# A change to a kernel

A Trainium2 kernel in raw Bass. Each change is traced through the code before it is run; then its result is given, and at the end why.

## The inputs

From the reference program:

~~~python
kernel_name = 'mk_decoder_postln_d1_seqx_r4_22a964'
~~~

The reference program's inputs, by name, type and shape:

~~~text
x: float32 [32, 256, 256]
ctx_1024: float32 [32, 120, 256]
L0_attn_latent_w: float32 [256, 72]
L0_attn_latent_b: float32 [72]
L0_attn_Wd_w: float32 [16, 256, 72]
L0_attn_Wd_b: float32 [16, 72]
L0_attn_out_w: float32 [1152, 256]
L0_attn_out_b: float32 [256]
L0_xattn_Wq: float32 [256, 16, 64]
L0_xattn_Wk: float32 [256, 16, 64]
L0_xattn_Wv: float32 [256, 16, 64]
L0_xattn_Wo: float32 [16, 64, 256]
L0_ffn_gate_w: float32 [16, 256]
L0_ffn_Wg: float32 [16, 512, 256]
L0_ffn_Wu: float32 [16, 512, 256]
L0_ffn_Wd: float32 [16, 256, 512]
L0_ffn_Ws_g: float32 [512, 256]
L0_ffn_Ws_u: float32 [512, 256]
L0_ffn_Ws_d: float32 [256, 512]
~~~

## The kernel

This version passes the check below. Parts that the changes do not touch are left out, as marked.

~~~python
from collections import namedtuple
from contextlib import ExitStack
import numpy as np
import concourse.bass as bass
from concourse import mybir
F32 = mybir.dt.float32
F32R = mybir.dt.float32r
U32 = mybir.dt.uint32
ALU = mybir.AluOpType
ACT = mybir.ActivationFunctionType
AXIS = mybir.AxisListType
P = 128
B, T, C = 32, 256, 256
H, L = 16, 72
S, DH = 120, 64
E, F = 16, 512
CAP = int(T * 2.0 / E)
KC = C // P
TT = T // P
NP = H // 2
SEQS = 4
# ... lines 22 to 36 left out
Later = namedtuple("Later", "own base")
def need(eng, sem, count):
    if not isinstance(count, int) or count > 0:
        if isinstance(sem, Later):
            eng.wait_ge(sem.own, sem.base + count)
        else:
            eng.wait_ge(sem, count)
def need_alone(eng, sem, count, spare):
    need(eng, sem, count)
    if not isinstance(count, int) or count > 0:
        eng.sem_inc(spare, 1)
def upto(J, g, per=1, more=0):
    return J * (BODY * per) + (per * (g + 1) + more)
def upto_seq(J, b, per=1, more=0):
    return J * (SEQS * per) + (per * (b + 1) + more)
def upto_pair(J, pr, per=1, more=0):
    return J * (SEQS // 2 * per) + (per * (pr + 1) + more)
def upto_two(J, b, per=1, more=0):
# ... lines 55 to 63 left out
def over_bodies(eng, body, first, end, after, begin=0):
    for J in range(begin, first):
# ... lines 66 to 69 left out
    for J in range(end, after):
        body(J)
def three(pe, out, stat_hi, stat_lo, mov_hi, mov_lo, start, stop):
    pe.matmul(out, stat_hi, mov_hi, start=start, stop=False, skip_group_check=True)
    pe.matmul(out, stat_hi, mov_lo, start=False, stop=False, skip_group_check=True)
    return pe.matmul(out, stat_lo, mov_hi, start=False, stop=stop, skip_group_check=True)
def two(pe, out, stat_hi, stat_lo, mov_hi, mov_lo, start, stop):
    pe.matmul(out, stat_hi, mov_hi, start=start, stop=False, skip_group_check=True)
    rows = slice(0, AT + REST)
    return pe.matmul(out, stat_lo[rows], mov_lo[rows], start=False, stop=stop, skip_group_check=True)
Engines = namedtuple("Engines", "sync gpsimd tensor scalar vector")
class Alloc:
# ... lines 82 to 85 left out
    def sb(self, name, shape, dt=F32):
        return self.ctx.enter_context(self.nc.sbuf_tensor(f"{self.tag}_{name}", shape, dt))
    def split(self, name, shape):
        return self.sb(name + "_hi", shape, F32R), self.sb(name + "_lo", shape, F32R)
    def sem(self, name):
        self.sems.append(self.nc.alloc_semaphore(name=f"{self.tag}_{name}"))
        return self.sems[-1]
# ... lines 93 to 95 left out
def f32(ap):
    return ap.bitcast(F32)
QT = H * L // P
DIRECT = 6
# ... lines 100 to 104 left out
GROUPS = B // 2
def upto_slot(J, g, per=1, more=0):
    return J * (SA_BODY * per) + (per * (g + 1) + more)
def upto_group(J, c, per=1, more=0):
    return J * (SA_GROUPS * per) + (per * (c + 1) + more)
def upto_row(J, c, i, per=1, more=0):
    return J * (2 * SA_GROUPS * per) + (per * (2 * c + i + 1) + more)
def upto_tile(J, t, per=1, more=0):
# ... lines 113 to 115 left out
def group_exists(J, c):
    return not isinstance(J, int) or 0 <= SA_GROUPS * J + c < GROUPS
# ... lines 118 to 125 left out
def moves(piece):
    _, first, end, _ = piece
# ... lines 128 to 136 left out
class CrossAhead:
    def __init__(self, al, first):
# ... lines 139 to 144 left out
        with ExitStack() as lent:
            self.w = {n: tuple(lent.enter_context(al.nc.sbuf_tensor(f"cross_{n}_{part}", self.shapes[n], F32R)) for part in ("hi", "lo"))
# ... lines 147 to 154 left out
def self_attention(nc, al, bank, ident, cross, d):
    x_hi, x_lo = al.split("xT", [P, 2, KC, 2, T])
# ... lines 157 to 159 left out
    kvT_a, kvT_b = al.sb("kvT_a", [P, 2, 2, T], F32R), al.sb("kvT_b", [P, 2, 2, T], F32R)
    wd_hi, wd_lo = al.split("wd", [P, KC, H * L])
    lw_hi, lw_lo = al.split("lw", [P, KC, P])
    xT_raw = al.sb("xT_raw", [P, KC, 2, T])
# ... lines 164 to 171 left out
    with ExitStack() as first:
        first.enter_context(nc.sbuf_tensor("sa_between", [P, (RING + 4) * 2 * 3 * P - 2 * KC * DIRECT * P], F32))
        wh_hi, wh_lo = (first.enter_context(nc.sbuf_tensor(f"sa_wh_{n}", [P, KC, DIRECT * P], F32R)) for n in ("hi", "lo"))
# ... lines 175 to 178 left out
        first.enter_context(nc.sbuf_tensor("sa_below", [P, 4 * RING * T + 2 * TT * C - used], F32))
# ... lines 180 to 187 left out
    obias, half = al.sb("obias", [P, C]), al.sb("half", [P, TT])
    stats, meanvar = al.sb("stats", [P, 2, TT, 6]), al.sb("meanvar", [P, 2, TT, 2])
    var_eps, rstd = al.sb("var_eps", [P, 2, TT]), al.sb("rstd", [P, 2, TT])
    Q, SC, TR, PV, O = bank[0], bank[1:3], bank[3:5], bank[5], bank[6:8]
    HEAD = Q, O[1], *TR, O[0], PV
    def first_body(J):
        return isinstance(J, int) and J == 0
    def heads_at(J, m):
        n = HEAD_SLOT.index(m) if first_body(J) and m in HEAD_SLOT else None
        return [(h, h // 2, h % 2) for h in (2 * n, 2 * n + 1)] if n is not None else []
    def skipped(J, t, h):
        return first_body(J) and t < QT and h < DIRECT
    def kv_bank(J, c):
# ... lines 201 to 207 stand in the diff
    x1_out, o_mm, o_read = cross.x1_out, cross.o_mm, cross.o_read
    q_in = [al.sem(f"q_in{i}") for i in range(2)]
    wh_in, head_mm, head_hi, head_lo, head_dup = (
        [al.sem(f"wh_in{n}") for n in range(DIRECT // 2)], al.sem("head_mm"), al.sem("head_hi"), al.sem("head_lo"), al.sem("head_dup"))
    xhi_done, xlo_done, xres_done = al.sem("xhi_done"), al.sem("xlo_done"), al.sem("xres_done")
    kvT_mm, kvT_done, kvTa_done, kvTb_done = al.sem("kvT_mm"), al.sem("kvT_done"), al.sem("kvTa_done"), al.sem("kvTb_done")
# ... lines 214 to 223 left out
    def wd_part(n):
        return slice(n * H * L // WD_PARTS, (n + 1) * H * L // WD_PARTS)
    def wh_part(n):
        return slice(n * 2 * P, (n + 1) * 2 * P)
    KV_MM, KV_TR = 0, 1
    Q_SLOT, Q_SLOT_FIRST = (2, 3, 5, 6, 8, 9, 11, 12, 14), (None, None, None, 6, 8, 10, 12, 13, 14)
# ... lines 230 to 237 stand in the diff
    X1_LATE, READ_LAST = 2 * GROUP + 7, 2 * GROUP - 2
    READ, STATS, RSTD, X1 = (LAST + OL + 1, LAST + OL + 2), (GROUP + 14, 2 * GROUP + 2), (GROUP + 15, 2 * GROUP + 3), (2 * GROUP + 2, 2 * GROUP + 5)
# ... lines 240 to 246 stand in the diff
    def ow_pair(p):
        return ow[:, :, 2 * p * C:2 * (p + 1) * C], ow_raw[:, p % OW_RING]
    def staged(J, m, behind):
        at = J * SA_BODY + m - STAGE_FROM - behind if isinstance(J, int) else -1
# ... lines 251 to 256 left out
    def due(J, m, at):
        return [((m - at[i]) // GROUP, i) for i in range(2) if (m - at[i]) % GROUP == 0 and group_exists(J, (m - at[i]) // GROUP)]
    def sync(sp):
        def load_wd(n):
            sp.dma_start(wd_raw[:, :, wd_part(n)], d["wd"].rearrange("(k p) n -> p k n", p=P)[:, :, wd_part(n)]).then_inc(wd_in[n], 16)
# ... lines 262 to 290 stand in the diff
                sp.dma_start(cross.x_raw[:, i], d["x1"][i].rearrange("(t p) c -> p t c", p=P)).then_inc(cross.x_in[i], 16)
                sp.dma_start(cross.cT_raw[:, :, i], d["ctxT"][i].rearrange("(k p) s -> p k s", p=P)).then_inc(cross.c_in, 16)
        def load_split(n, halves, landed):
            for h in halves:
                sp.dma_start(f32(cross.flat(n)[h]), d["cw"][n, h]).then_inc(landed, 16)
        def load_weights(m):
            if m == WV_IN:
                sp.wait_ge(cross.st_out, 32 * W_PIECES * len(CROSS))
                sp.wait_ge(q_mm, QT * GROUPS)
                load_split(0, (0, 1), cross.wv_in)
            if m == WK_IN:
                sp.wait_ge(q_in[0], moved(0, GROUPS * QT - 2))
                sp.wait_ge(q_in[1], moved(0, GROUPS * QT - 1))
# ... lines 304 to 314 left out
        def slot(J, m):
# ... lines 316 to 319 left out
            for k, n, j in staged(J, m, -4):
# ... lines 321 to 324 left out
                cols = slice(j * W_COLS, (j + 1) * W_COLS)
                raw = d[n][:, cols] if n == "wo" else d[n].rearrange("(k p) n -> p k n", p=P)[:, j * W_COLS // (H * DH), j * W_COLS % (H * DH):][:, 0:W_COLS]
                sp.dma_start(cross.st_raw[:, k % 2], raw).then_inc(cross.raw_in, 16)
            for k, n, j in staged(J, m, 2):
                need(sp, sthi_done, k + 1)
                need(sp, stlo_done, k + 1)
                for h, part in enumerate((cross.st_hi, cross.st_lo)):
                    sp.dma_start(d["cw"][CROSS.index(n), h][:, j * W_COLS:(j + 1) * W_COLS], f32(part[:])).then_inc(cross.st_out, 16)
            c, u = m // GROUP, m % GROUP
            t = tile_at(J, m)
            if t is not None and group_exists(J, c):
# ... lines 336 to 338 left out
                for h, lo, end, row in pieces(j):
# ... lines 340 to 342 left out
                    landed = q_in[t % 2]
                    sp.dma_start(f32(q[lo:end, r, hh]), f32(q_tile[row:row + n, t % 2])).then_inc(landed, 16)
                    if end > REST:
                        at = max(lo, REST)
                        sp.dma_start(f32(q[L + at - REST:L + end - REST, r, hh, 0]),
                                     f32(q_tile[row + at - lo:row + n, t % 2, 0])).then_inc(landed, 16)
                    if lo < REST:
                        to = min(end, REST)
                        sp.dma_start(f32(q[AT + lo:AT + to, r, hh, 1]), f32(q_tile[row:row + to - lo, t % 2, 0])).then_inc(landed, 16)
            if u == X_NEXT and group_exists(J, c + 1):
                need(sp, xlo_done, upto_row(J, c, 1))
                load_xT(J, c + 1)
            if first_body(J):
                for p, at in OW_LOAD.items():
                    if m == at:
                        sp.wait_ge(ow_done, p - OW_RING + 1)
                        load_ow(p)
            for c, i in due(J, m, RES_IN):
                need(sp, o_read, upto_row(J, c, i - 2))
                sp.dma_start(x_res[:, i], d["x"][J * (2 * SA_GROUPS) + (2 * c + i)].rearrange("(t p) c -> p t c", p=P)).then_inc(res_in[i], 16)
            for c, i in due(J, m, x1_at(J, m)):
                need(sp, x1_done, upto_row(J, c, i, TT))
# ... lines 365 to 384 stand in the diff
        def slot(J, m):
            for h, r, hh in heads_at(J, m):
                pool.wait_ge(head_hi, h + 1)
# ... lines 388 to 406 left out
            if u == KV_MM and group_exists(J, c):
                need(pool, p_done, upto_slot(J, m - IL, 2))
                need_alone(pool, kvTa_done, upto_group(J, c), spare_pool)
                pool.tensor_scalar(kvT_b[0:L, c], f32(kvT_a[0:L, c]), 1.0, 1.0, ALU.mult, ALU.mult).then_inc(kvTb_done, 1)
                need(pool, kvTb_done, upto_group(J, c, 2, -1))
                pool.tensor_tensor(kvT_b[AT:AT + REST, c], kvT[0:REST], f32(kvT_b[0:REST, c]), ALU.subtract).then_inc(kvTb_done, 1)
                need(pool, kvTb_done, upto_group(J, c, 2))
            if u in X_SPLIT and group_exists(J, c + 1):
                split_x(J, c + 1, X_SPLIT.index(u))
            for c, i in due(J, m, x1_at(J, m)):
# ... lines 417 to 419 left out
                    pool.tensor_scalar(x1[:, i, t], res[:, i, t], meanvar[:, i, t, 0:1], rstd[:, i, t:t + 1],
                                       ALU.subtract, ALU.mult).then_inc(x1_done, 1)
                if x1_at(J, m)[i] == X1_LATE:
# ... lines 423 to 429 stand in the diff
                need(pool, xres_done, upto_row(J, c, i, TT))
            for c, i in due(J, m, RSTD):
                need(pool, ve_done, upto_row(J, c, i))
# ... lines 433 to 443 stand in the diff
                r, k = p % RING, c % 2
                if g % GROUP == 0:
                    need(pe, kvTa_done, upto_group(J, c))
                    need(pe, kvTb_done, upto_group(J, c, 2))
                if first_body(J) and c == 0 and i == 0 and p < DIRECT // 2:
                    pe.wait_ge(head_lo, 2 * p + 2)
                    pe.wait_ge(head_dup, 2 * p + 2)
                elif i == 0:
                    for t in (c * QT + p, c * QT + p + 1):
                        need(pe, q_in[t % 2], moved(J, t))
                for hh in range(2):
                    need(pe, s_read, upto_slot(J, g - 1, 4, 2 * hh - 2))
                    for t in range(TT):
                        tk, keys = slice(t * P, t * P + P), slice(0, (t + 1) * P)
                        mm = two(pe, SC[hh][:, t * T:t * T + (t + 1) * P], q[:, r, hh, 0, i, tk], q[:, r, hh, 1, i, tk],
# ... lines 459 to 479 stand in the diff
                w = slice(j * P, j * P + P)
                if first_body(J) and t in SPLIT_BEFORE:
                    pe.wait_ge(w_lo, SPLIT_BEFORE[t])
                if j == 0 and kv_bank(J, c) is Q:
                    need(pe, kv_done, upto_group(J, c))
                elif first_body(J) and t == DIRECT // 2:
# ... lines 486 to 488 left out
                for k in range(KC):
                    mm = three(pe, Q[:], wd_hi[:, k, w], wd_lo[:, k, w], x_hi[:, c, k], x_lo[:, c, k], k == 0, k == KC - 1)
                mm.then_inc(q_mm, 1)
            g = m - PL
            if slot_exists(J, g):
# ... lines 494 to 499 left out
                three(pe, out, kv_hi[:, k, i, 0], kv_lo[:, k, i, 0], pT_hi[:, r, :, 0:T], pT_lo[:, r, :, 0:T], True, False)
                three(pe, out[:, :, P:T], kv_hi[:, k, i, 1], kv_lo[:, k, i, 1], pT_hi[:, r, :, T:3 * P],
                      pT_lo[:, r, :, T:3 * P], False, True).then_inc(pv_mm, 1)
            g = m - TL
            if slot_exists(J, g):
                r = g % RING
                for hh in range(2):
                    need(pe, p_done, upto_slot(J, g, 2, hh - 1))
                    need(pe, pTlo_done, upto_slot(J, g - 1, 2, hh - 1))
                    for n in range(3):
# ... lines 510 to 515 stand in the diff
                        mm = pe.transpose(kv_bank(J, c)[:, i * T + t * P:i * T + t * P + P], kvT[:, i, t * P:t * P + P], ident[:])
                mm.then_inc(kv_tr, 1)
            g = m - OL
            if slot_exists(J, g):
# ... lines 520 to 522 left out
                if first_body(J) and c == 0 and i == 0:
                    pe.wait_ge(ow_done, p + 1)
                if p == 0:
                    need(pe, o_read, upto_row(J, c, i - 2))
                for hh in range(2):
                    w = slice((2 * p + hh) * C, (2 * p + hh + 1) * C)
                    for t in range(TT):
                        tk = slice(t * P, t * P + P)
# ... lines 531 to 534 left out
    def scalar(act):
        def split_weight(k):
            name, n = SPLITS[k]
            if name == "lw":
                act.wait_ge(lw_in, 16)
                act.activation(lw_hi[:], lw_raw[:], ACT.Copy).then_inc(w_hi, 1)
            elif name == "wh":
                act.wait_ge(wh_in[n], 16)
                act.activation(wh_hi[:, :, wh_part(n)], wh_raw[:, :, wh_part(n)], ACT.Copy).then_inc(w_hi, 1)
            else:
                act.wait_ge(wd_in[n], 16)
                act.activation(wd_hi[:, :, wd_part(n)], wd_raw[:, :, wd_part(n)], ACT.Copy).then_inc(w_hi, 1)
        def split_ow(p):
            part, raw = ow_pair(p)
            act.wait_ge(ow_in[p % OW_RING], 32 * (p // OW_RING + 1))
            act.activation(part, raw, ACT.Copy).then_inc(owhi_done, 1)
        def split_x(J, c, i):
            need(act, xT_in, upto_group(J, c, 32))
            need(act, q_mm, upto_tile(J, (c - 1) * QT - 1))
            act.activation(x_hi[:, c % 2, :, i], xT_raw[:, :, i], ACT.Copy).then_inc(xhi_done, 1)
# ... lines 555 to 563 stand in the diff
            if u == KV_MM and group_exists(J, c):
                need(act, kvT_mm, upto_group(J, c))
                need(act, kv_tr, upto_group(J, c - 1))
                need(act, kvTa_done, upto_group(J, c - 1))
                need(act, kvTb_done, upto_group(J, c - 1, 2))
                act.activation(kvT[:].rearrange("p i t -> p (i t)"), kv_bank(J, c)[:], ACT.Identity, bias=lbias[:, 0:1]).then_inc(kvT_done, 1)
                need(act, s_mm, upto_slot(J, (c - 1) * GROUP - 1, 2))
                act.activation(kvT_a[:, c].rearrange("p i t -> p (i t)"), kv_bank(J, c)[:], ACT.Identity, bias=lbias[:, 0:1]).then_inc(kvT_done, 1)
            for h, r, hh in heads_at(J, m):
                act.wait_ge(head_mm, h + 1)
                act.activation(q[:, r, hh, 0].rearrange("p i t -> p (i t)"), HEAD[h][:], ACT.Identity,
                               bias=hbias[:, h:h + 1]).then_inc(head_hi, 1)
            t = tile_at(J, m)
            if t is not None and group_exists(J, c):
# ... lines 578 to 583 left out
            if slot_exists(J, g):
                r = g % RING
                need(act, pv_mm, upto_slot(J, g))
                if first_body(J) and g == 0:
                    act.wait_ge(w_lo, len(SPLITS))
# ... lines 589 to 591 left out
            if slot_exists(J, g):
                r = g % 2
                for hh in range(2):
# ... lines 595 to 597 left out
                    act.activation(pT_hi[:, r, hh], TR[hh][:, 0:3 * P], ACT.Copy).then_inc(pThi_done, 1)
            if u == KV_TR and group_exists(J, c):
                need(act, kv_tr, upto_group(J, c))
                need(act, pv_mm, upto_slot(J, (c - 1) * GROUP - 1))
                act.activation(kv_hi[:, c].rearrange("p i t l -> p (i t l)"), kv_bank(J, c)[:], ACT.Copy).then_inc(kvhi_done, 1)
            g = m - SL
            if slot_exists(J, g):
                r = g % RING
                for hh in range(2):
                    for t in range(TT):
                        n = 2 * hh + t
                        need(act, s_read, upto_slot(J, g, 4, n - 3))
                        cols = slice(0, P) if t == 0 else slice(P, 3 * P)
                        act.activation(prob[:, r, hh, cols], prob[:, r, hh, cols], ACT.Exp, bias=shift[:, r, n:n + 1],
                                       scale=-1.0, accum_out=total[:, r, n:n + 1]).then_inc(exp_done, 1)
            if u in X_SPLIT and group_exists(J, c + 1):
                split_x(J, c + 1, X_SPLIT.index(u))
            if first_body(J):
                for k, at in SPLIT_SLOT.items():
                    if m == at:
                        split_weight(k)
                if m in OW_HI:
                    split_ow(OW_HI.index(m))
# ... lines 621 to 626 left out
    def vector(dve):
        def split_weight(k):
            name, n = SPLITS[k]
            hi, lo, raw, cols = {"lw": (lw_hi, lw_lo, lw_raw, slice(None)), "wh": (wh_hi, wh_lo, wh_raw, n is not None and wh_part(n)),
                                 "wd": (wd_hi, wd_lo, wd_raw, n is not None and wd_part(n))}[name]
            dve.wait_ge(w_hi, k + 1)
            dve.tensor_tensor(lo[:, :, cols], raw[:, :, cols], f32(hi[:, :, cols]), ALU.subtract).then_inc(w_lo, 1)
        def split_ow(p):
            part, raw = ow_pair(p)
            dve.wait_ge(owhi_done, p + 1)
            dve.scalar_tensor_tensor(out=part, in0=f32(part), scalar=minus_low[:, 0:1], in1=raw,
                                     op0=ALU.mult, op1=ALU.add).then_inc(ow_done, 1)
        def split_first_x(i):
            dve.wait_ge(xhi_done, i + 1)
            dve.tensor_tensor(x_lo[:, 0, :, i], xT_raw[:, :, i], f32(x_hi[:, 0, :, i]), ALU.subtract).then_inc(xlo_done, 1)
        dve.sem_inc(qlo_done, DIRECT // 2)
        split_first_x(0)
# ... lines 644 to 651 stand in the diff
            if slot_exists(J, g):
                r = g % RING
                need(dve, p_tr, upto_slot(J, g - RING, 2))
                for hh in range(2):
                    need_alone(dve, s_mm, upto_slot(J, g, 2, hh - 1), spare_dve)
                    for t in range(TT):
                        n = 2 * hh + t
                        cols = slice(0, P) if t == 0 else slice(P, 3 * P)
                        dve.tensor_tensor_reduce(
# ... lines 661 to 672 stand in the diff
                                         op0=ALU.add, op1=ALU.subtract).then_inc(head_lo, 1)
            t = tile_at(J, m)
            if t is not None and group_exists(J, c):
# ... lines 676 to 680 left out
            if u == KV_MM and group_exists(J, c):
# ... lines 682 to 691 left out
            if slot_exists(J, g):
                r = g % 2
                for hh in range(2):
                    need(dve, pThi_done, upto_slot(J, g, 2, hh - 1))
                    dve.tensor_tensor(pT_lo[:, r, hh], TR[hh][:, 0:3 * P], f32(pT_hi[:, r, hh]),
                                      ALU.subtract).then_inc(pTlo_done, 1)
            if u == KV_TR and group_exists(J, c):
                need(dve, kvhi_done, upto_group(J, c))
                dve.tensor_tensor(kv_lo[:, c].rearrange("p i t l -> p (i t l)"), kv_bank(J, c)[:],
# ... lines 701 to 707 left out
            for c, i in due(J, m, STATS):
# ... lines 709 to 712 left out
                for t in range(TT):
                    dve.bn_aggr(meanvar[:, i, t], stats[:, i, t]).then_inc(mv_done, 1)
                need(dve, mv_done, upto_row(J, c, i, TT))
# ... lines 716 to 722 stand in the diff
            for k, n, j in staged(J, m, 1):
                need(dve, sthi_done, k + 1)
# ... lines 725 to 731 stand in the diff
            "kv_done": Later(kv_done, GROUPS), "qlo_done": Later(qlo_done, QT * GROUPS), "ylo_done": Later(ylo_done, B * NP),
            "inv_done": Later(inv_done, B * NP), "st_done": Later(st_done, B * TT), "mv_done": Later(mv_done, B * TT),
            "ve_done": Later(ve_done, B), "rstd_done": Later(rstd_done, B), "xres_done": Later(xres_done, B * TT), "x1_done": Later(x1_done, B * TT)}
    return Engines(sync, gpsimd, tensor, scalar, vector), done
def cross_attention(nc, al, bank, ident, weight_of, token_of, first, cross, d):
# ... lines 737 to 741 left out
    xT_hi, xT_lo = al.split("xT", [P, 2, KC, T])
# ... lines 743 to 761 left out
    value, index = al.sb("value", [SEQS * E, CAP]), al.sb("index", [SEQS * E, CAP], U32)
# ... lines 763 to 768 left out
    XT, M, QK, SC, TR, CX, O = *bank[0:3], bank[3:5], *bank[5:8]
# ... lines 770 to 777 left out
    const, gate_in, gatehi_done, gate_done = al.sem("const"), al.sem("gate_in"), al.sem("gatehi_done"), al.sem("gate_done")
    x_in, c_in, res_in = cross.x_in, cross.c_in, al.sem("res_in")
# ... lines 780 to 797 left out
    QL, SL, IL, TL, CL, OL = 2, 4, 5, 6, 8, 10
# ... lines 799 to 812 left out
    def sync(sp):
        def slot(J, m):
# ... lines 815 to 821 left out
            if m % NP == 0:
# ... lines 823 to 827 left out
                if isinstance(J, int) and J == 0 and i == 2:
                    for k in range(2):
                        sp.wait_ge(cross.x1_out[k], 16 * GROUPS)
# ... lines 831 to 837 left out
                if seq_exists(J, i - 2):
                    need(sp, o_read, upto_seq(J, i - 3))
                    sp.dma_start(x_res[:], d["x1"][J * SEQS + (i - 2)].rearrange("(t p) c -> p t c", p=P)).then_inc(res_in, 16)
# ... lines 841 to 848 left out
    def gpsimd(pool):
        def first_values():
            pool.wait_ge(cross.o_mm, B * NP)
            pool.memset(half[:], -0.5).then_inc(const, 1)
# ... lines 853 to 855 left out
            for n, t in enumerate(zeros):
                pool.wait_ge(const, n + 1)
                pool.memset(f32(t), 0.0).then_inc(const, 1)
            pool.wait_ge(const, 13)
            for q in range(SEQS):
                pool.iota(first_token[:, q], pattern=[[T * SEQS, BODIES]], base=T * q, channel_multiplier=0,
# ... lines 862 to 899 left out
    def tensor(pe):
        first_use = {1: ((cross.wv_in, 32),), QL: ((cross.wkq_in, 64),), QL + 1: ((vlo_done, 1),), SL: ((const, 5),),
                     SL + 1: ((vlo_done, 2),), CL: ((const, 7), (cross.o_read, B)), OL: ((cross.wo_in, 32),), SL + NP: ((const, 11),),
                     CL + NP: ((const, 13),), GATE: ((gate_done, 1),)}
        def slot(J, m):
            if isinstance(J, int) and J == 0 and m in first_use:
                for sem, count in first_use[m]:
# ... lines 907 to 915 left out
            if u is not None:
# ... lines 917 to 920 left out
                pe.transpose(INDEX_T, index_f[:], ident[0:SEQS * E, 0:SEQS * E]).then_inc(iv_tr, 1)
# ... lines 922 to 961 left out
            if step_exists(J, g):
# ... lines 963 to 966 left out
                Q, K = qk_bank(J, g)[:, 0:T], qk_bank(J, g)[:, T:T + 2 * S]
# ... lines 968 to 1011 left out
            if m % NP == GATE % NP and seq_exists(J, (m - GATE) // NP):
# ... lines 1013 to 1015 left out
                for k in range(KC):
                    both = gate[:, k].rearrange("p h e -> p (h e)")
                    for h in range(2):
                        mm = pe.matmul(GATE_T, both, x2T[:, h, k], start=k == 0 and h == 0, stop=k == KC - 1 and h == 1,
                                       skip_group_check=True)
# ... lines 1021 to 1038 left out
    def scalar(act):
        def slot(J, m):
# ... lines 1041 to 1086 left out
            if step_exists(J, g):
# ... lines 1088 to 1090 left out
                act.activation(pT_hi[:, r].rearrange("s h t -> s (h t)"), TR[0:S, :], ACT.Copy).then_inc(pThi_done, 1)
# ... lines 1092 to 1128 left out
    def vector(dve):
        def slot(J, m):
# ... lines 1131 to 1245 left out
            for n in range(ROUNDS):
                u = group_at(J, m, ROUND_AT[n])
                if u is not None:
# ... lines 1249 to 1254 left out
                    dve.max_index(index[:, at], value[:, at], left[:]).then_inc(found, 1)
# ... lines 1256 to 1259 left out
            if u is not None:
                need(dve, found, (J + (u + 1)) * ROUNDS)
                dve.tensor_copy(index_f[:], index[:]).then_inc(as_float, 1)
# ... lines 1263 to 1284 left out
CHUNK = 512
# ... lines 1286 to 1327 left out
class FirstExpert:
    def __init__(self, al):
        with ExitStack() as lent:
            self.raw = lent.enter_context(al.nc.sbuf_tensor("first_w_raw", [P, N_W], F32))
            self.hi, self.lo = (lent.enter_context(al.nc.sbuf_tensor(f"first_w_{n}", [P, N_W], F32R)) for n in ("hi", "lo"))
            self.x_raw = lent.enter_context(al.nc.sbuf_tensor("first_x_raw", [P, 2, TILES, C], F32))
            self.next_raw = lent.enter_context(al.nc.sbuf_tensor("next_w_raw", [P, N_W], F32))
            lent.enter_context(al.nc.sbuf_tensor("first_between", [P, 2 * N_W], F32))
# ... lines 1336 to 1346 left out
        self.w_hi, self.w_lo = [first.hi, first.next_hi], [first.lo, first.next_lo]
# ... lines 1348 to 1359 left out
def experts(al, bank, ident, weight_of, token_of, ahead, first, done, d):
    w_raw, w_hi, w_lo, w_in, whi_done, wlo_done = (
# ... lines 1362 to 1364 left out
    x_hi, x_lo = al.split("x", [P, 2, KC, CHUNK])
# ... lines 1366 to 1371 left out
    xhi_done, xlo_done = done["qhi_done"], done["ylo_done"]
    tokens_done, to_tokens_done, x_tr = done["x1_done"], done["xres_done"], done["s_mm"]
    spare_pool, spare_act, spare_dve = (first.spare[n] for n in ("pool", "act", "dve"))
    g_mm, u_mm, gelu_done, hid_done = done["pv_mm"], al.sem("u_mm"), done["yhi_done"], al.sem("hid_done")
    hhi_done, hlo_done = al.sem("hhi_done"), al.sem("hlo_done")
    d_mm, act_out, dve_out = done["p_tr"], al.sem("act_out"), al.sem("dve_out")
# ... lines 1378 to 1388 left out
    const, shared_lo = done["const"], al.sem("shared_lo")
    sx_in = done["res_in"]
    y_out = [al.sem(f"y_out{i}") for i in range(2)]
    res_in = done["xT_in"]
# ... lines 1393 to 1398 left out
    def starts(J, b, n=0):
        return isinstance(J, int) and 2 * J + b == n
    def n_of(J, n, per=1, more=0):
# ... lines 1402 to 1430 left out
    def sync(sp):
# ... lines 1432 to 1452 left out
        def shared_body(J):
            for i in range(2):
# ... lines 1455 to 1457 left out
                if two_exists(J, i - 2):
# ... lines 1459 to 1462 left out
                    sp.dma_start(x_res[:], d["acc"][J * 2 + (i - 2)].rearrange("(t p) c -> p t c", p=P)).then_inc(res_in.own, 16)
# ... lines 1464 to 1475 left out
    def gpsimd(pool):
# ... lines 1477 to 1522 left out
        def shared():
            pool.memset(half[:], -0.5).then_inc(const.own, 1)
# ... lines 1525 to 1527 left out
    def tensor(pe):
        def split_done(J, n, part):
            e, _ = of_chunk(J, n)
# ... lines 1531 to 1646 left out
    def scalar(act):
        def split(J, e, part):
# ... lines 1649 to 1653 left out
            act.activation(w_hi[e][:, at], w_raw[e][:, at], ACT.Copy).then_inc(whi_done, 1)
# ... lines 1655 to 1681 left out
        def rows(J, n):
            if exists(J, n):
# ... lines 1684 to 1688 left out
                ins.then_inc(xhi_done.own, 1)
# ... lines 1690 to 1724 left out
    def vector(dve):
        def split(J, e, part):
            at = PARTS[part]
            need(dve, whi_done, split_by(J, e, part))
            dve.tensor_tensor(w_lo[e][:, at], w_raw[e][:, at], f32(w_hi[e][:, at]), ALU.subtract).then_inc(wlo_done, 1)
# ... lines 1730 to 1757 left out
        def rows(J, n):
            if exists(J, n):
                i = n % 2
                need(dve, xhi_done, n_of(J, n))
                for k in range(KC):
                    ins = dve.tensor_tensor(x_lo[:, i, k], xt_bank(J, n)[k][:], f32(x_hi[:, i, k]), ALU.subtract)
                ins.then_inc(xlo_done.own, 1)
        def evict(J, n):
            if exists(J, n):
                i, (_, c) = n % 2, of_chunk(J, n)
# ... lines 1768 to 1776 left out
        def shared_body(J):
            for m in range(2):
                b = m - SNL
                if two_exists(J, b):
                    need(dve, sd_mm, upto_two(J, b))
                    need(dve, res_in, J * 32 + 16 * (b + 1))
# ... lines 1783 to 1822 left out
def program(nc, d):
    with ExitStack() as ctx:
        al = Alloc(nc, ctx, "all")
        bank = [ctx.enter_context(nc.psum_tensor(f"bank{i}", [P, 512], F32)) for i in range(8)]
# ... lines 1827 to 1841 stand in the diff
            cross = CrossAhead(Alloc(nc, lent, "early", whole_program), first)
            with ExitStack() as sa_lent:
                sa, done = self_attention(nc, Alloc(nc, sa_lent, "sa", whole_program), bank, ident, cross, d)
            ca = cross_attention(nc, Alloc(nc, lent, "ca", whole_program), bank, ident, weight_of, token_of, first, cross, d)
        ahead = ExpertWeights(Alloc(nc, ctx, "ahead", whole_program), first)
        ex = experts(Alloc(nc, ctx, "ex", whole_program), bank, ident, weight_of, token_of, ahead, first, done, d)
        with nc.Block() as block:
            @block.sync
            def _(sp):
                chunk_part, shared = ex.sync(sp)
                whole(sp, sa.sync(sp), ca.sync(sp), chunk_part, SA_BODIES, SA_BODIES, BODIES, BODIES + 1, 2, XBODIES)
                shared()
            @block.gpsimd
            def _(pool):
                chunk_part, shared = ex.gpsimd(pool)
                whole(pool, sa.gpsimd(pool), ca.gpsimd(pool), chunk_part, SA_BODIES, SA_BODIES, BODIES, BODIES + 1, 2, XBODIES + 1)
                shared()
            @block.tensor
            def _(pe):
                chunk_part, shared = ex.tensor(pe)
                whole(pe, sa.tensor(pe), ca.tensor(pe), chunk_part, SA_BODIES, SA_BODIES, BODIES, BODIES + 2, 2, XBODIES + 1)
                shared()
            @block.scalar
            def _(act):
                chunk_part, shared = ex.scalar(act)
                whole(act, sa.scalar(act), ca.scalar(act), chunk_part, SA_BODIES, SA_BODIES, BODIES, BODIES + 2, 2, XBODIES + 1)
                shared()
            @block.vector
            def _(dve):
                chunk_part, shared = ex.vector(dve)
                whole(dve, sa.vector(dve), ca.vector(dve), chunk_part, SA_BODIES, SA_BODIES, BODIES, BODIES + 2, 2, XBODIES + 1)
                shared()
def kernel(**inputs):
# ... lines 1875 to 1883 left out
    laid = {
        "x": a("x"), "xT": t("x"), "ctxT": t("ctx_1024"),
        "wd": a("L0_attn_Wd_w").transpose(1, 0, 2).reshape(C, H * L),
        "lw": again(a("L0_attn_latent_w"), 1),
        "wh": again(a("L0_attn_Wd_w")[:DIRECT], 2).transpose(1, 0, 2).reshape(C, DIRECT * P),
# ... lines 1889 to 1892 left out
        "obias": np.broadcast_to(a("L0_attn_out_b"), (P, C)),
# ... lines 1894 to 1902 left out
    for name, v in laid.items():
# ... lines 1904 to 1911 left out
~~~

## The check

Each version is built for the chip and then run in the instruction-level simulator with its race detector on. The run must end, and the outputs must be finite and agree with the reference within bounds. A version can fail by a data race, a semaphore race, a deadlock, NaN or inf, wrong values, a read of memory that it has not written, or a refusal by the build. The simulator fills memory that was never written with NaN and refuses most reads of bytes that still belong to an earlier tile.

## Change 1, to the kernel above

~~~diff
--- before.py
+++ after.py
@@ -201,7 +201,7 @@
         return PV if isinstance(J, int) and SA_GROUPS * J + c == 0 else Q
     lw_in, bias_in, w_hi, w_lo, const = al.sem("lw_in"), al.sem("bias_in"), al.sem("w_hi"), al.sem("w_lo"), al.sem("const")
     wd_in = [al.sem(f"wd_in{n}") for n in range(WD_PARTS)]
-    owhi_done, ow_done, obias_in = al.sem("owhi_done"), al.sem("ow_done"), al.sem("obias_in")
+    owhi_done, ow_done, x1_obias_in = al.sem("owhi_done"), al.sem("ow_done"), al.sem("x1_obias_in")
     ow_in = [al.sem(f"ow_in{n}") for n in range(OW_RING)]
     xT_in = al.sem("xT_in")
     res_in = [al.sem(f"res_in{i}") for i in range(2)]
@@ -230,8 +230,10 @@
     HEAD_SLOT = (1, 2, 7)
     SPLITS = ("lw", None), ("wh", 0), ("wh", 1), ("wd", 1), ("wh", 2), ("wd", 2), ("wd", 3), ("wd", 0)
     SPLIT_SLOT = {2: 0, 3: 2, 4: 3, 5: 6, 6: 8, 7: 9}
+    SPLIT_LO_SLOT = {2: 0, 3: 2, 4: 3, 5: 7, 6: 9, 7: 10}
     SPLIT_BEFORE = {3: 4, 4: 6, 5: 6, 6: 7, 7: 7, 8: 7, QT: 8}
     X_NEXT, X_SPLIT = 3, (8, 11)
+    WARM, CONST = 9, 11
     SL, IL, TL, PL, OL = 6, 7, 8, 10, 12
     LAST = GROUP - 2
     RES_IN, RES = (13, 14), (GROUP + 6, GROUP + 9)
@@ -240,7 +242,7 @@
     STAGE_FROM, STAGE_STEP = 40, 6
     sthi_done, stlo_done = Later(owhi_done, NP), Later(ow_done, NP)
     WV_IN, WK_IN, WQ_HI_IN, WQ_LO_IN, WO_IN = 0, 1, 2, 4, 6
-    OW_LOAD, OW_HI = {3: 6, 4: 13, 5: 15, 6: 17, 7: 19}, (None, 10, 12, 14, 16, 18, 20, 22)
+    OW_LOAD, OW_HI = {3: 6, 4: 13, 5: 15, 6: 17, 7: 19}, (4, 10, 12, 14, 16, 18, 20, 22)
     def tile_at(J, m):
         slots = Q_SLOT_FIRST if isinstance(J, int) and J == 0 and m < GROUP else Q_SLOT
         return m // GROUP * QT + slots.index(m % GROUP) if m % GROUP in slots else None
@@ -262,29 +264,33 @@
         def load_xT(J, c):
             for i in range(2):
                 sp.dma_start(xT_raw[:, :, i], d["xT"][J * (2 * SA_GROUPS) + (2 * c + i)].rearrange("(k p) t -> p k t", p=P)).then_inc(xT_in, 16)
+        def load_first_xT(i, landed):
+            sp.dma_start(xT_raw[:, :, i], d["xT"][i].rearrange("(k p) t -> p k t", p=P)).then_inc(landed, 16)
         def load_ow(p):
             for a, name in enumerate(("ow_a", "ow_b")):
                 sp.dma_start(ow_raw[:, p % OW_RING, a], d[name][:, 2 * p * C:2 * (p + 1) * C]).then_inc(ow_in[p % OW_RING], 16)
         def load_wh(n):
             sp.dma_start(wh_raw[:, :, wh_part(n)], d["wh"].rearrange("(k p) n -> p k n", p=P)[:, :, wh_part(n)]).then_inc(wh_in[n], 16)
-        load_xT(0, 0)
+        sp.sem_inc(xT_in, 16)
+        load_first_xT(0, xT_in)
         sp.dma_start(lw_raw[:], d["lw"].rearrange("(k p) n -> p k n", p=P)).then_inc(lw_in, 16)
+        load_first_xT(1, x1_obias_in)
         load_wh(0)
         for to, name in ((lbias, "lbias"), (hbias, "hbias"), (qbias, "qbias")):
             sp.dma_start(to[:], d[name]).then_inc(bias_in, 16)
         sp.sem_inc(q_in[0], 16 * (TILE_MOVES[0] + TILE_MOVES[2]))
         sp.sem_inc(q_in[1], 16 * (TILE_MOVES[1] + sum(moves(piece) for piece in pieces(3) if piece[0] < DIRECT)))
         load_wh(1)
-        load_ow(0)
         load_wd(1)
         load_wh(2)
         load_wd(2)
         load_wd(3)
         load_wd(0)
+        load_ow(0)
         load_ow(1)
         load_ow(2)
-        sp.dma_start(obias[:], d["obias"]).then_inc(obias_in, 16)
-        sp.wait_ge(const, 8)
+        sp.dma_start(obias[:], d["obias"]).then_inc(x1_obias_in, 16)
+        sp.wait_ge(const, CONST)
         def load_cross():
             for i in range(2):
                 sp.wait_ge(x1_out[i], 16)
@@ -365,20 +371,24 @@
                 sp.dma_start(d["x1"][J * (2 * SA_GROUPS) + (2 * c + i)].rearrange("(t p) c -> p t c", p=P), x1[:, i]).then_inc(x1_out[i], 16)
         return slot
     def gpsimd(pool):
+        pool.memset(f32(kvT_b[:, 0]), 0.0).then_inc(const, 1)
+        pool.memset(ident[:], 0.0).then_inc(const, 1)
         pool.memset(mask[:], 0.0).then_inc(const, 1)
         pool.memset(half[:], -0.5).then_inc(const, 1)
         pool.memset(minus_low[:], -1.0).then_inc(const, 1)
-        pool.memset(f32(kvT_b[:]), 0.0).then_inc(const, 1)
-        pool.wait_ge(const, 4)
-        pool.memset(f32(q[64:96, :, :, 1]), 0.0).then_inc(const, 1)
-        pool.wait_ge(const, 5)
+        pool.memset(f32(kvT_b[:, 1]), 0.0).then_inc(const, 1)
+        pool.wait_ge(const, 6)
+        pool.affine_select(out=ident[:], in_=ident[:], compare_op=ALU.not_equal, fill=1.0, base=0,
+                           pattern=[[-1, P]], channel_multiplier=1).then_inc(const, 1)
         pool.affine_select(out=minus_low[:], in_=minus_low[:], compare_op=ALU.is_ge, fill=0.0, base=-L,
                            pattern=[[0, 1]], channel_multiplier=1).then_inc(const, 1)
         pool.affine_select(out=mask[:, 0], in_=mask[:, 0], compare_op=ALU.is_ge, fill=MASKED, base=0,
                            pattern=[[-1, P]], channel_multiplier=1).then_inc(const, 1)
         pool.affine_select(out=mask[:, 2], in_=mask[:, 2], compare_op=ALU.is_ge, fill=MASKED, base=0,
                            pattern=[[-1, P]], channel_multiplier=1).then_inc(const, 1)
-        pool.wait_ge(const, 8)
+        pool.wait_ge(const, CONST - 1)
+        pool.memset(f32(q[64:96, :, :, 1]), 0.0).then_inc(const, 1)
+        pool.wait_ge(const, CONST)
         def split_x(J, c, i):
             need(pool, xhi_done, upto_row(J, c, i))
             pool.tensor_tensor(x_lo[:, c % 2, :, i], xT_raw[:, :, i], f32(x_hi[:, c % 2, :, i]), ALU.subtract).then_inc(xlo_done, 1)
@@ -423,7 +433,7 @@
                     pool.wait_ge(x1_done, upto_row(J, c, i, TT))
             for c, i in due(J, m, RES):
                 if isinstance(J, int) and J * SA_GROUPS + c == 0 and i == 0:
-                    pool.wait_ge(obias_in, 16)
+                    pool.wait_ge(x1_obias_in, 32)
                 need(pool, res_in[i], upto_group(J, c, 16))
                 for t in range(TT):
                     pool.tensor_tensor(x_res[:, i, t], x_res[:, i, t], obias[:], ALU.add).then_inc(xres_done, 1)
@@ -433,11 +443,35 @@
                 pool.tensor_tensor(rstd[:, i], var_eps[:, i], half[:], ALU.pow).then_inc(rstd_done, 1)
         return slot
     def tensor(pe):
-        first_use = {KV_MM: (w_lo, 1), HEAD_SLOT[0]: (w_lo, 2), HEAD_SLOT[1]: (w_lo, 3)}
         pe.sem_inc(q_mm, DIRECT // 2)
+        pe.wait_ge(const, 1)
+        for _ in range(WARM):
+            pe.matmul(TR[0][:], kvT_b[:, 0, 0, 0:P], kvT_b[:, 0].rearrange("p i t -> p (i t)"), start=True, stop=True, skip_group_check=True)
+        def first_latents():
+            for i in range(2):
+                out = kv_bank(0, 0)[:, i * T:i * T + T]
+                pe.wait_ge(w_hi, 1)
+                pe.wait_ge(xhi_done, i + 1)
+                for k in range(KC):
+                    pe.matmul(out, lw_hi[:, k], x_hi[:, 0, k, i], start=k == 0, stop=False, skip_group_check=True)
+                pe.wait_ge(w_lo, 1)
+                for k in range(KC):
+                    pe.matmul(out, lw_lo[:, k], x_hi[:, 0, k, i], start=False, stop=False, skip_group_check=True)
+                pe.wait_ge(xlo_done, i + 1)
+                for k in range(KC):
+                    mm = pe.matmul(out, lw_hi[:, k], x_lo[:, 0, k, i], start=False, stop=k == KC - 1, skip_group_check=True)
+            mm.then_inc(kvT_mm, 1)
+        def head(h):
+            w = slice(h * P, h * P + P)
+            pe.wait_ge(w_hi, SPLITS.index(("wh", h // 2)) + 1)
+            for k in range(KC):
+                pe.matmul(HEAD[h][:], wh_hi[:, k, w], x_hi[:, 0, k], start=k == 0, stop=False, skip_group_check=True)
+                pe.matmul(HEAD[h][:], wh_hi[:, k, w], x_lo[:, 0, k], start=False, stop=False, skip_group_check=True)
+            pe.wait_ge(w_lo, SPLITS.index(("wh", h // 2)) + 1)
+            for k in range(KC):
+                mm = pe.matmul(HEAD[h][:], wh_lo[:, k, w], x_hi[:, 0, k], start=False, stop=k == KC - 1, skip_group_check=True)
+            mm.then_inc(head_mm, 1)
         def slot(J, m):
-            if isinstance(J, int) and J == 0 and m in first_use:
-                pe.wait_ge(*first_use[m])
             g = m - SL
             if slot_exists(J, g):
                 c, p, i = g // GROUP, g % GROUP // 2, g % 2
@@ -459,21 +493,18 @@
                                  kvT_a[:, k, i, keys], kvT_b[:, k, i, keys], True, True)
                     mm.then_inc(s_mm, 1)
             c, u = m // GROUP, m % GROUP
-            if u == KV_MM and group_exists(J, c):
+            if first_body(J) and m == KV_MM:
+                first_latents()
+            elif u == KV_MM and group_exists(J, c):
                 need(pe, xlo_done, upto_row(J, c, 1))
                 need(pe, qlo_done, upto_tile(J, c * QT - 1))
                 for k in range(KC):
                     mm = three(pe, kv_bank(J, c)[:], lw_hi[:, k], lw_lo[:, k], x_hi[:, c, k], x_lo[:, c, k], k == 0, k == KC - 1)
                 mm.then_inc(kvT_mm, 1)
             for h, _, _ in heads_at(J, m):
-                w = slice(h * P, h * P + P)
-                if h // 2 == 2:
-                    pe.wait_ge(w_lo, 5)
                 if HEAD[h] is PV:
                     pe.wait_ge(kv_done, 1)
-                for k in range(KC):
-                    mm = three(pe, HEAD[h][:], wh_hi[:, k, w], wh_lo[:, k, w], x_hi[:, c, k], x_lo[:, c, k], k == 0, k == KC - 1)
-                mm.then_inc(head_mm, 1)
+                head(h)
             t = tile_at(J, m)
             if t is not None and group_exists(J, c):
                 j = t % QT
@@ -510,6 +541,8 @@
                         mm = pe.transpose(TR[hh][:, n * P:n * P + P], prob[:, r, hh, n * P:n * P + P], ident[:])
                     mm.then_inc(p_tr, 1)
             if u == KV_TR and group_exists(J, c):
+                if first_body(J) and c == 0:
+                    pe.wait_ge(const, CONST)
                 need(pe, kvT_done, upto_group(J, c, 2))
                 for i in range(2):
                     for t in range(TT):
@@ -555,9 +588,9 @@
         act.sem_inc(qhi_done, DIRECT // 2)
         split_x(0, 0, 0)
         split_weight(0)
+        act.wait_ge(x1_obias_in, 16)
         split_x(0, 0, 1)
         split_weight(1)
-        split_ow(0)
         act.wait_ge(bias_in, 48)
         def slot(J, m):
             c, u = m // GROUP, m % GROUP
@@ -644,8 +677,7 @@
         split_weight(0)
         split_first_x(1)
         split_weight(1)
-        dve.wait_ge(const, 8)
-        split_ow(0)
+        dve.wait_ge(const, CONST - 1)
         def slot(J, m):
             c, u = m // GROUP, m % GROUP
             g = m - SL
@@ -661,12 +693,17 @@
                             out=prob[:, r, hh, cols], in0=SC[hh][:, t * T:t * T + (t + 1) * P],
                             in1=mask[:].rearrange("p a s -> p (a s)")[:, cols], scale=-SELF_SCALE, scalar=-MASKED,
                             op0=ALU.add, op1=ALU.min, accum_out=shift[:, r, n:n + 1]).then_inc(s_read, 1)
+            if first_body(J):
+                for k, at in SPLIT_LO_SLOT.items():
+                    if m == at and SPLIT_SLOT[k] < at:
+                        split_weight(k)
             g = m - IL
             if slot_exists(J, g):
                 r = g % RING
                 need(dve, exp_done, upto_slot(J, g, 4))
                 dve.reciprocal(inverse[:, r], total[:, r]).then_inc(inv_done, 1)
             for h, r, hh in heads_at(J, m):
+                dve.wait_ge(const, CONST)
                 dve.wait_ge(head_hi, h + 1)
                 dve.scalar_tensor_tensor(out=q[0:L, r, hh, 1].rearrange("p i t -> p (i t)"), in0=HEAD[h][0:L], scalar=hbias[0:L, h:h + 1],
                                          in1=f32(q[0:L, r, hh, 0].rearrange("p i t -> p (i t)")),
@@ -716,7 +753,7 @@
                 dve.tensor_scalar(var_eps[:, i], meanvar[:, i, :, 1], EPS, None, ALU.add).then_inc(ve_done, 1)
             if first_body(J):
                 for k, at in SPLIT_SLOT.items():
-                    if m == at:
+                    if m == at and SPLIT_LO_SLOT[k] == at:
                         split_weight(k)
                 if m - 1 in OW_HI:
                     split_ow(OW_HI.index(m - 1))
@@ -725,7 +762,7 @@
                 dve.scalar_tensor_tensor(out=cross.st_lo[:], in0=cross.st_raw[:, k % 2], scalar=scale_of(n),
                                          in1=f32(cross.st_hi[:]), op0=ALU.mult, op1=ALU.subtract).then_inc(stlo_done.own, 1)
         return slot
-    done = {"const": Later(const, 8), "xT_in": Later(xT_in, 32 * GROUPS), "res_in": [Later(res_in[i], 16 * GROUPS) for i in range(2)],
+    done = {"const": Later(const, CONST), "xT_in": Later(xT_in, 32 * GROUPS), "res_in": [Later(res_in[i], 16 * GROUPS) for i in range(2)],
             "kvT_mm": Later(kvT_mm, GROUPS), "kv_tr": Later(kv_tr, GROUPS), "q_mm": Later(q_mm, QT * GROUPS), "s_mm": Later(s_mm, 2 * B * NP),
             "p_tr": Later(p_tr, 2 * B * NP), "pv_mm": Later(pv_mm, B * NP), "xhi_done": Later(xhi_done, B), "kvhi_done": Later(kvhi_done, GROUPS),
             "qhi_done": Later(qhi_done, QT * GROUPS), "yhi_done": Later(yhi_done, B * NP), "kvTa_done": Later(kvTa_done, GROUPS),
@@ -1827,15 +1864,6 @@
         ident = al.sb("ident", [P, P])
         token_of = al.sb("token_of", [P, E, GATHERS], U32)
         weight_of = al.sb("weight_of", [P, E, GATHERS])
-        made = al.sem("made")
-        with nc.Block() as block:
-            @block.gpsimd
-            def _(pool):
-                pool.memset(ident[:], 0.0).then_inc(made, 1)
-                pool.wait_ge(made, 1)
-                pool.affine_select(out=ident[:], in_=ident[:], compare_op=ALU.not_equal, fill=1.0, base=0,
-                                   pattern=[[-1, P]], channel_multiplier=1).then_inc(made, 1)
-                pool.wait_ge(made, 2)
         whole_program = Alloc(nc, ctx, "whole")
         first = FirstExpert(whole_program)
         with ExitStack() as lent:
~~~

### Trace

1. The hunks in the diff's order.
- `obias_in` becomes `x1_obias_in`.
- `SPLIT_LO_SLOT`, `WARM = 9` and `CONST = 11` are added.
- `OW_HI[0]` goes from None to 4.
- Sync: `xT_in` gets a plain +16, x row 0 goes on `xT_in`, x row 1 on `x1_obias_in`, `load_ow(0)` moves after the wd loads, and `obias` also lands on `x1_obias_in`.
- Pool: `ident` is built here, the `kvT_b` memset is split in two, and the q memset goes last.
- Pool `RES` waits for `x1_obias_in` at 32.
- Tensor: nine warm matmuls into TR[0], `first_latents` and `head` with their own waits; KV_TR waits for CONST.
- Scalar waits for `x1_obias_in` at 16 before row 1; `split_ow(0)` leaves its prologue.
- Vector waits for CONST-1, splits lows by `SPLIT_LO_SLOT`, and waits for CONST before head lows.
- `done["const"]` takes CONST. The block with `made` is gone.

2. Count of `const`. Six memsets: kvT_b[:, 0], ident, mask, half, minus_low, kvT_b[:, 1] bring 6. Four affine_selects (ident, minus_low, two of mask) bring 10. The q memset brings 11. `pool.wait_ge(const, CONST - 1)` is 10 and `CONST` is 11, so every total matches, and `Later(const, CONST)` carries 11 onward.

3. Does the removal of the `made` block leave a reader of ident early? The printed first reader in this phase is the KV_TR transpose in slot 1 of body 0, guarded by `pe.wait_ge(const, CONST)`. Probability transposes start at TL = 8 on the same engine. Affine_select on ident follows `pool.wait_ge(const, 6)`, so its memset has completed on all cores. Closed.

4. Warm matmuls. `pe.wait_ge(const, 1)` is met by the first Pool memset, kvT_b[:, 0]; all increments come from one FIFO engine. Stationary is [128, 128], moving [128, 512], output TR[0] of 512 fp32: one bank, legal. The memset of kvT_b[:, 1] touches other bytes. Can Pool overwrite kvT_b[:, 0] during the warm reads? Its write waits for `kvTa_done`, which follows `kvT_done`, which follows `kvT_mm`, and that increment sits on a later matmul. Matmuls complete in program order. TR[0] is next written by head 2 on PE with start=True. Nothing reads the warm results in TR[0] before that.

5. `first_latents`, bank PV. For i = 0: columns 0:256, start at k = 0, six matmuls, stop at the last. For i = 1: columns 256:512, start at k = 0 clears the bits of the whole bank, yet only bits; group 0 is finished and its data stays. Then `kvT_mm` becomes 1. It waits for w_hi 1, xhi 1 then 2, w_lo 1, xlo 1 then 2. No interleaving of open groups occurs.

6. Heads. Slot 1: h = 0, 1 wait for w_hi 2 and w_lo 2. Slot 2: h = 2, 3 wait for 3 and 3. Slot 7: h = 4, 5 wait for `SPLITS.index(("wh", 2)) + 1` = 5. x_hi and x_lo of both rows are covered by the xhi 2 and xlo 2 waits in step 5. Head 5 is PV and keeps its `kv_done` wait.

7. Low splits. Vector: k = 2 in slot 0, 3 in 2, 4 in 3, 5 in 7, 6 in 9, 7 in 10. The two conditions, `SPLIT_SLOT[k] < at` and `SPLIT_LO_SLOT[k] == at`, divide them: 5, 6, 7 early in the slot, and 2, 3, 4 at its end. None runs twice: for k = 5, SPLIT_SLOT is 6 and SPLIT_LO_SLOT[5] is 7, so the end-of-slot test fails. Order stays k = 0..7, so w_lo counts keep their meaning. Tile 4 in slot 8 wants w_lo 6, issued in slot 7; tile 6 in slot 12 wants 7, issued in slot 9. Scalar wants 8 at PV of g = 0, slot 10, issued by Vector early in slot 10 after w_hi 8 from Scalar slot 9. No cycle shows.

8. Output weights. Scalar splits pair 0 in slot 4, Vector in slot 5, before pair 1 in 10 and 11. PE wants ow_done 1 in slot 12; sync wants ow_done 1 in slot 6 for `load_ow(3)`. Both are supplied. minus_low is ready by `dve.wait_ge(const, CONST - 1)`.

9. The q memset covers partitions 64..95 of q[..., 1]. Vector's head low writes partitions 0..71 of the same half, overlapping 64..71; `dve.wait_ge(const, CONST)` orders it. Scalar writes only half 0. Sync waits for CONST before its slots.

10. `xT_in`. `sp.sem_inc(xT_in, 16)` plus 16 from row 0 gives 32, and Scalar needs 32. Only one DMA feeds it until `load_xT(0, 1)`, which is behind `xlo_done` 2. All 16 of row 0 are therefore required. The skill's DMA page says a DMA's semaphore must be 0 at first use; the unchanged q_in lines also pre-increment, but that alone settles nothing. Arithmetic gives a sound full count here.

11. `x1_obias_in`. Writers: `load_first_xT(1, x1_obias_in)` with +16, and `sp.dma_start(obias[:], d["obias"]).then_inc(x1_obias_in, 16)` with +16. Waits: Scalar `act.wait_ge(x1_obias_in, 16)`, Pool at 32. Between the two issues sync runs load_wh(0), three biases, load_wh(1), load_wd(1), load_wh(2), three more wd, three load_ow and semaphore increments. Is there any wait among them? None: the first is `sp.wait_ge(const, CONST)`, after the obias DMA. So both may be in flight.

12. Can the value 16 be met by a mix? The DMA page of the Trainium skill says each participating engine posts its own +1, that completion is not FIFO per issuing engine, and that two in-flight DMAs sharing one semaphore let a wait pass early. Take 15 engines done with row 1 and one lagging; an engine that has already drained its part of obias adds a second +1, giving 16. Scalar then runs `split_x(0, 0, 1)` and reads xT_raw[:, :, 1] while a share is missing. Its other wait, `xT_in` 32, concerns row 0 only. No later wait precedes the read. The intermediate count 16 is thus satisfiable by different increments.

13. Does something else close it? Obias's issue depends on no act progress, and being many transfers later on one queue is issue order, not completion. The wait for 32 on Pool is the full total and is sound, but it guards obias only.

14. Weighing. Counts, warm matmuls, latents, heads and const ordering hold. The one defect is the shared semaphore with a wait at half its total. It is met in Scalar's prologue, before anything else. It concerns the wait itself, independent of whether a given run loses data; the stale read is only its possible consequence. The forecast is a semaphore race at `act.wait_ge(x1_obias_in, 16)`.

Verdict before the run: it fails with a semaphore race (chance of passing: 12 in 100).

### Result

The version failed with a semaphore race.

~~~text
SemaphoreRace: SP (I-74) increments semaphore 140:sa_x1_obias_in from 16 to 32 and is not ordered after Activation (I-33172)'s wait for it >= 16, which can be met by SP (I-55) (incremented it to 16) and also by this update: on hardware the wait may pass after either.
~~~

## Trying a fix

Steps 11 and 12 found it: on sa_x1_obias_in, Activation (I-33172) waits for 16, which SP's I-55, x row 1, or I-74, `obias`, can help meet. A repair must order the `obias` increment after row 1's; a Sync wait before that issue does so without another semaphore.

~~~diff
--- before.py
+++ after.py
@@ -290,4 +290,5 @@
         load_ow(1)
         load_ow(2)
+        sp.wait_ge(x1_obias_in, 16)
         sp.dma_start(obias[:], d["obias"]).then_inc(x1_obias_in, 16)
         sp.wait_ge(const, CONST)
~~~

When Sync waits, only row 1 can raise the semaphore, so 16 means all of row 1, and the `obias` increments come after those that Scalar counts. Pool's 32 remains the full total. Row 1 was issued earlier and needs no engine's progress, so the new wait closes no cycle; `xT_in` receives its next load only behind `xlo_done`. The remaining risk is a second fault, in the warm matmuls or the moved splits, that the first message hid. Chance of passing: 86 in 100.

The patched version passed the check.

The run confirms that the new Sync wait closes the reported race and that the risks named in the forecast do not show in the simulator; no chip ran the patched version. The wait cures the fault: 16 can now mean only row 1. It gives up the overlap of the `obias` transfer with row 1's. The "must" before the run is too strict: the `obias` issue could also be ordered after Scalar's wait, and a separate semaphore for row 1, with Pool's total lowered to 16, would need no such order.

## Why change 1 failed

The rule is that an increment which a wait for at least a count did not count, and which could help meet it, must be ordered after that wait, or after the increments that it counted. The message reports a breach of it, and the Trainium skill's page on DMA gives the hardware reason, as step 12 says. Before the change `obias_in` was a separate semaphore, and both x rows were on `xT_in`, awaited at their full 32. On a chip Scalar could then read part of x row 1 before it has landed (not run).

The trace in hindsight. The forecast was right. Step 12 decided it, with step 11 showing no Sync wait between the two issues; both hold. Step 14's "before anything else" is loose, since `split_x(0, 0, 0)` and `split_weight(0)` precede that wait in Scalar's prologue. Recounted: `const` is 6 + 4 + 1 = 11; `first_latents` issues six matmuls per row; low splits 5, 6, 7 fall in slots 7, 9, 10. Step 8's "sync wants ow_done 1 in slot 6" rests on `OW_RING`, whose value is left out, and step 7's slot for Scalar's wait for 8 rests on a left-out assignment of `g`. Step 4's link from `kvTa_done` back to `kvT_done` also rests on lines left out. The patched version keeps the new `const`, warm-up and split order, so those doubts are settled for the simulator only, as is the pre-incremented `xT_in` of step 10.

To carry over. When a change puts two DMAs, or any two increments, on one semaphore and a wait asks for less than their total, check that the increment which the wait does not count, where it could help meet the wait, is ordered after that wait, or after the increments that the wait counts; between two DMAs, issue order on the queue does not supply this.
